# A change to a kernel

A Trainium2 kernel in raw Bass. Each change is traced through the code before it is run; then its result is given, and at the end why.

## The inputs

From the reference program:

~~~python
kernel_name = 'mk_seq_postln_d1_jaxref_r8_7190a7'
_drawn_inputs = setup_inputs
def setup_inputs(seed: int=0):
    np.random.seed(seed)
    _w = jnp.asarray
    def _L0_attn_setup():
        import jax, jax.numpy as jnp
        import numpy as np
        B, T, C, H = (2, 256, 128, 16)
        R = 32
        LORA_SCALE = 0.5
        HD = C // H
        def lora_linear(x, w, b, la, lb):
            return x @ w.T + b + LORA_SCALE * (x @ la.T @ lb.T)
        key = jax.random.key(seed)
        ks = jax.random.split(key, 8)
        std = 0.02
        return {'x': jax.random.normal(ks[0], (B, T, C), jnp.float32), 'w_attn': jax.random.normal(ks[1], (3 * C, C), jnp.float32) * std, 'b_attn': jnp.zeros((3 * C,), jnp.float32), 'la_attn': jax.random.normal(ks[2], (R, C), jnp.float32) * std, 'lb_attn': jax.random.normal(ks[3], (3 * C, R), jnp.float32) * std, 'w_proj': jax.random.normal(ks[4], (C, C), jnp.float32) * std, 'b_proj': jnp.zeros((C,), jnp.float32), 'la_proj': jax.random.normal(ks[5], (R, C), jnp.float32) * std, 'lb_proj': jax.random.normal(ks[6], (C, R), jnp.float32) * std}
    _L0_attn_in = _L0_attn_setup()
    def _L0_ffn_setup():
        import jax, jax.numpy as jnp
        import numpy as np
        NUM_EXPERTS = 8
        TOP_K = 2
        B, T, D, F = (4, 256, 128, 352)
        key = jax.random.key(seed)
        ks = jax.random.split(key, 5)
        return {'x': jax.random.normal(ks[0], (B, T, D), dtype=jnp.float32), 'router_w': jax.random.normal(ks[1], (D, NUM_EXPERTS), dtype=jnp.float32) * 0.02, 'gate_proj': jax.random.normal(ks[2], (NUM_EXPERTS, D, F), dtype=jnp.float32) * 0.02, 'up_proj': jax.random.normal(ks[3], (NUM_EXPERTS, D, F), dtype=jnp.float32) * 0.02, 'down_proj': jax.random.normal(ks[4], (NUM_EXPERTS, F, D), dtype=jnp.float32) * 0.02}
    _L0_ffn_in = _L0_ffn_setup()
    _d = {'L0_attn_x': _L0_attn_in['x'], 'L0_attn_w_attn': _L0_attn_in['w_attn'], 'L0_attn_b_attn': _L0_attn_in['b_attn'], 'L0_attn_la_attn': _L0_attn_in['la_attn'], 'L0_attn_lb_attn': _L0_attn_in['lb_attn'], 'L0_attn_w_proj': _L0_attn_in['w_proj'], 'L0_attn_b_proj': _L0_attn_in['b_proj'], 'L0_attn_la_proj': _L0_attn_in['la_proj'], 'L0_attn_lb_proj': _L0_attn_in['lb_proj'], 'L0_ffn_router_w': _L0_ffn_in['router_w'], 'L0_ffn_gate_proj': _L0_ffn_in['gate_proj'], 'L0_ffn_up_proj': _L0_ffn_in['up_proj'], 'L0_ffn_down_proj': _L0_ffn_in['down_proj']}
    _x0 = _d['L0_attn_x']
    _d['L0_attn_x'] = jax.random.normal(jax.random.fold_in(jax.random.key(seed), 1), (4, 512, 128), dtype=_x0.dtype)
    del _x0
    return _d
def setup_inputs(seed=0):
    import zlib
    import numpy as np
    out = dict(_drawn_inputs(seed))
    spreads = {'L0_attn_b_attn': (0.0, 0.398), 'L0_attn_b_proj': (0.0, 0.1)}
    factors = {'L0_attn_w_attn': 8.0,
     'L0_attn_la_attn': 8.0,
     'L0_attn_lb_attn': 8.0,
     'L0_attn_la_proj': 8.0,
     'L0_attn_lb_proj': 8.0,
     'L0_ffn_router_w': 8.0,
     'L0_ffn_gate_proj': 8.0,
     'L0_ffn_up_proj': 8.0,
     'L0_ffn_down_proj': 8.0}
    for name, (base, spread) in spreads.items():
        noise = np.random.default_rng([zlib.crc32(name.encode()), seed]).standard_normal(out[name].shape)
        drawn = base * np.exp(spread * noise) if base else spread * noise
        out[name] = jnp.asarray(drawn.astype(out[name].dtype))
    for name, factor in factors.items():
        out[name] = (out[name] * factor).astype(out[name].dtype)
    return out
~~~

## The kernel

This version passes the check below. Parts that the changes do not touch are left out, as marked.

~~~python
from contextlib import ExitStack
import math
import concourse.bass as bass
from concourse import mybir
ALU = mybir.AluOpType
ACT = mybir.ActivationFunctionType
F32 = mybir.dt.float32
BF16 = mybir.dt.bfloat16
I32 = mybir.dt.int32
U32 = mybir.dt.uint32
AX_X = mybir.AxisListType.X
P = 128
def causal_attention_then_top2_experts(
    nc: bass.Bass,
    x: bass.AP, w_attn: bass.AP, b_attn: bass.AP, la_attn: bass.AP, lb_attn: bass.AP,
    w_proj: bass.AP, b_proj: bass.AP, la_proj: bass.AP, lb_proj: bass.AP,
    router_w: bass.AP, gate_proj: bass.AP, up_proj: bass.AP, down_proj: bass.AP,
    out: bass.AP, parts_scratch: bass.AP, rows_scratch: bass.AP, chosen_scratch: bass.AP,
):
    B, T, C = x.shape
# ... lines 21 to 24 left out
    SCALE = float(D) ** -0.5
# ... lines 26 to 28 left out
    F = gate_proj.shape[2]
    TOKENS = B * T
# ... lines 31 to 41 left out
    FC = [(c, min(P, F - c)) for c in range(0, F, P)]
    NFC = len(FC)
    REGION = TOKENS + 2 * P
    MAX_TILES = TOKENS // P
    ET = (2 * TOKENS + E * (P - 1)) // P
    def sure_tiles(batches):
        return -(-(2 * batches * T - E * (P - 1)) // P)
    TILES_FROM = (0, sure_tiles(B - 2), sure_tiles(B - 1), ET)
    PHASES = len(TILES_FROM) - 1
    OLD_TILES = (2 * (B - 1) * T + E * (P - 1)) // P
    LISTS = 2 * E
    ROW = C + 2
# ... lines 54 to 60 left out
    with ExitStack() as ctx:
# ... lines 62 to 80 left out
        identf = sb("identf", [P, P])
        identb = sb("identb", [P, P], BF16)
        before = sb("before", [P, P], BF16)
# ... lines 84 to 159 left out
        counts = sb("counts", [P, PHASES, E])
# ... lines 161 to 170 left out
        ends = sb("ends", [P, LISTS])
        tile_no = sb("tile_no", [P, ET, 1])
        past = reuse((ET - TILES_FROM[PHASES - 1]) * LISTS)
        pastn = reuse((ET - TILES_FROM[PHASES - 1]) * LISTS)
        expert_f = sb("expert_f", [P, ET])
        first_f = sb("first_f", [P, ET])
        behind = sb("behind", [P, ET])
        expert_of = sb("expert_of", [P, ET], I32)
        row_of = sb("row_of", [P, ET], I32)
        fill_f = sb("fill_f", [P, E])
        fill_row = sb("fill_row", [P, E], I32)
        region_f = sb("region_f", [P, E])
        fill = sb("fill", [P, 2, ROW])
        GUW = sb("GUW", [P, E, 2, F])
        DW = sb("DW", [P, E, NFC, C])
        up_front = GUW[:, 0:E // 2].rearrange("p e w f -> p (e w f)")
        up_back = GUW[:, E // 2:E].rearrange("p e w f -> p (e w f)")
        down_flat = DW[:, :, :, :].rearrange("p e k c -> p (e k c)")
        early_parts, late_parts = parts_in(early[:, 0:2 * PARTS * T]), parts_in(down_flat[:, 0:2 * PARTS * T])
        parts = [early_parts[:, 0], early_parts[:, 1], late_parts[:, 0], late_parts[:, 1]]
        values = up_front[:, 0:B * T].rearrange("p (b t) -> p b t", b=B)
        qk = up_back[:, 0:4 * T].rearrange("p (b s t) -> p b s t", b=2, s=2)
        taken = [0]
# ... lines 194 to 203 stand in the diff
        xg, ys = old_stacks(Qs, ET, ROW), old_stacks(Ks, ET, C)
        back_halves = [stack[:, QPB * (B - 1):G].rearrange("p g c t -> p (g c t)").bitcast(F32)
                       .rearrange("p (b j t c) -> p b j t c", b=B // 2, j=2, t=TB) for stack in (Qs, Ks)]
        def back(b, j, t0=0, t1=TB):
            return back_halves[b % 2][:, b // 2, j, t0:t1]
        slot = [pb(f"slot{i}", [P, 2 * T]) for i in range(3)]
        pvo = pb("pvo", [P, T])
        misc = pb("misc", [P, T])
        def bank(b):
            return misc[:, :] if b < B - 1 else slot[2][:, T:2 * T]
        lb_loaded, w_loaded, la_loaded, late_loaded, bqk_loaded = sem("lb_loaded"), sem("w_loaded"), sem("la_loaded"), sem("late_loaded"), sem("bqk_loaded")
        x_loaded = [sem(f"x_loaded{b}") for b in range(B)]
        consts_ready, ident_ready, ident0, mask_ready = sem("consts_ready"), sem("ident_ready"), sem("ident0"), sem("mask_ready")
        ones_ready, masks_loaded = sem("ones_ready"), sem("masks_loaded")
        ones_loaded = [sem(f"ones_loaded{b}") for b in range(B)]
        weights_full, weights_out = sem("weights_full"), sem("weights_out")
        xT_full, xT_out = sem("xT_full"), sem("xT_out")
        q_full, k_full, v_full = sem("q_full"), sem("k_full"), sem("v_full")
        qk_out, v_out = sem("qk_out"), sem("v_out")
        split_rest, values_out = sem("split_rest"), sem("values_out")
        late_rest, late_mid = sem("late_rest"), sem("late_mid")
        high_out, mid_out, low_out = ([sem(f"{part}_out{s}") for s in range(2)] for part in ("high", "mid", "low"))
        stacks_loaded = [sem(f"stacks_loaded{b}") for b in range(B)]
# ... lines 227 to 243 left out
        shift1_ready, residual_done, prefix_read = sem("shift1_ready"), sem("residual_done"), sem("prefix_read")
# ... lines 245 to 248 left out
        tables_ready = [sem(f"tables_ready{p}") for p in range(PHASES)]
# ... lines 250 to 252 left out
        xgT_full, xgT_ready = sem("xgT_full"), sem("xgT_ready")
        gate_full, gu_full, silu_done, h_ready = sem("gate_full"), sem("gu_full"), sem("silu_done"), sem("h_ready")
        weights_ready, y_full, ys_ready = sem("weights_ready"), sem("y_full"), sem("ys_ready")
# ... lines 256 to 268 left out
        def s_view(n, i, at):
            return slot[n][:, :].rearrange("p (c k) -> p c k", c=2)[:, :, at:at + (i + 1) * HALF]
        def t_view(u, n):
            kb, _, heads = T_UNITS[u]
            return slot[n][:, :].rearrange("p (a c k) -> p a c k", a=2, k=[512, 512, 256, 128][kb])[:, :, 0:heads // 2, 0:PW[kb]]
# ... lines 274 to 280 left out
        PIECES = ((0, 1, 0, FIRST_CHANNELS), (1, QPB, FIRST_CHANNELS, P))
        KEYS_HIGH = sum(part == 0 for part in K_PARTS)
        def stack_rows(eng, b, s, part):
            for e in range(PRODUCTS):
                if (Q_PARTS, K_PARTS)[s][e] == part:
                    eng.dma_start((Qs, Ks)[s][e:P:BLOCK, QPB * b:QPB * (b + 1)].rearrange("p g c t -> p (g c t)"),
                                  parts[b][:, s, part, :]).then_inc(stacks_loaded[b], 16)
        def first_rows(eng, s, part, piece, loaded):
            g0, g1, n0, n1 = PIECES[piece]
            for e in range(PRODUCTS):
                if (Q_PARTS, K_PARTS)[s][e] == part:
                    eng.dma_start((Qs, Ks)[s][e:P:BLOCK, g0:g1].rearrange("p g c t -> p (g c t)"),
                                  parts[0][n0:n1, s, part, :]).then_inc(loaded, 16)
        def wait_first_group(eng):
            eng.wait_ge(first_loaded, 16 * (2 * PRODUCTS - KEYS_HIGH))
            eng.wait_ge(keys_loaded[0], 16 * KEYS_HIGH)
        def wait_other_groups(eng):
            eng.wait_ge(stacks_loaded[0], 16 * (2 * PRODUCTS - KEYS_HIGH))
            eng.wait_ge(keys_loaded[1], 16 * KEYS_HIGH)
        def free_rows(a):
            return slice(HALF * a + PRODUCTS, HALF * a + PRODUCTS + BLOCK * PARTS, BLOCK)
        def clear_stacks(eng, b):
            for stack in (Qs, Ks):
# ... lines 304 to 311 stand in the diff
        def _(sp):
            sp.dma_start(X[:, 0:TB, :], x_tiles[:, 0:TB, :]).then_inc(x_loaded[0], 16)
            sp.dma_start(LB[:, 0:3, :], lb_attn.rearrange("(j p) r -> p j r", p=P)).then_inc(lb_loaded, 16)
            sp.dma_start(WA[:, :, :], w_attn.rearrange("(j p) c -> p j c", p=P)).then_inc(w_loaded, 16)
            sp.dma_start(LA[:, 0, :], la_attn).then_inc(la_loaded, 16)
            for b in range(1, B):
                sp.dma_start(X[:, b * TB:(b + 1) * TB, :], x_tiles[:, b * TB:(b + 1) * TB, :]).then_inc(x_loaded[b], 16)
                if b == 1:
                    for s in range(2):
                        for _, _, n0, n1 in PIECES:
                            sp.dma_start(bqkf[n0:n1, s:s + 1], b_attn[s * C + n0:s * C + n1].rearrange("(g a d) -> a d g", a=2, d=D),
                                         allow_slow_non_contiguous=True).then_inc(bqkf_loaded, 16)
            def load_parts(b, s):
                sp.wait_ge(cleared[b], 1)
                sp.wait_ge(high_out[s], b + 1)
                stack_rows(sp, b, s, 0)
                sp.wait_ge(*((mid_out[s], b + 1) if b < 2 else (late_mid, 2 * (b - 2) + s + 1)))
                stack_rows(sp, b, s, 1)
                sp.wait_ge(low_out[s], b + 1)
                stack_rows(sp, b, s, 2)
            def store_maxrows(g):
                sp.wait_ge(mT_copied, g + 1)
                for a in range(2):
                    sp.dma_start(Qs[free_rows(a), g].rearrange("e c (i q) -> e (c i) q", q=HALF),
                                 mT[:, g % 2, HALF * a:HALF * (a + 1)]).then_inc(maxrows[g % 2], 16)
            def load_expert(e):
                for w, src in enumerate((gate_proj, up_proj)):
                    sp.dma_start(GUW[:, e, w, :], src[e]).then_inc(experts_loaded, 16)
                full = F // P
                sp.dma_start(DW[:, e, 0:full, :], down_proj[e, 0:full * P, :].rearrange("(k p) c -> p k c", p=P)).then_inc(experts_loaded, 16)
                sp.dma_start(DW[0:F - full * P, e, full, :], down_proj[e, full * P:F, :]).then_inc(experts_loaded, 16)
# ... lines 343 to 371 left out
            def first_row(j):
                return sp.value_load(row_of[0:1, bass.ds(j, 1)], min_val=0, max_val=E * REGION - P)
            def load_rows(j):
                ring = j % RING
                at = first_row(j)
                if j >= RING:
                    sp.wait_ge(xg_loaded[ring], 16 * (j // RING))
                sp.dma_start(xg[:, j, :], rows_scratch[bass.ds(at, P), :]).then_inc(xg_loaded[ring], 16)
            sp.wait_ge(tables_ready[0], 1)
# ... lines 381 to 383 left out
            for j in range(TILES_FROM[1]):
                load_rows(j)
            sp.wait_ge(tables_ready[1], 1)
            sp.wait_ge(scattered[B - 2], 2 * TB * 16)
            for j in range(TILES_FROM[1], TILES_FROM[2] - E // 2):
                load_rows(j)
            sp.wait_ge(fills_ready, 1)
            for e in range(E):
                if e % 2 == 0:
                    load_rows(TILES_FROM[2] - E // 2 + e // 2)
                at = sp.value_load(fill_row[0:1, e:e + 1], min_val=e * REGION, max_val=e * REGION + TOKENS)
                sp.dma_start(rows_scratch[bass.ds(at, 2 * P), :].rearrange("(p a) c -> p (a c)", a=2),
                             fill[:, :, :].rearrange("p a c -> p (a c)")).then_inc(filled, 16)
            sp.wait_ge(tables_ready[2], 1)
            sp.wait_ge(scattered[B - 1], 2 * TB * 16)
            sp.wait_ge(filled, 16 * E)
            for j in range(TILES_FROM[2], ET):
# ... lines 401 to 406 left out
            for r in range(RING):
                sp.wait_ge(y_scattered[r], 16 * len(range(r, ET, RING)))
# ... lines 409 to 419 left out
        def _(pool):
            pool.dma_start(RW[:, :], router_w).then_inc(rw_loaded, 16)
            pool.memset(identf[:, :], 0.0).then_inc(ident0, 1)
# ... lines 423 to 425 left out
            pool.affine_select(out=identf[:, :], in_=identf[:, :], compare_op=ALU.not_equal, fill=1.0,
# ... lines 427 to 437 left out
            pool.tensor_copy(identb[:, :], identf[:, :]).then_inc(consts_ready, 1)
            for h in range(2):
                other = slice(HALF * (1 - h), HALF * (2 - h))
                pool.tensor_copy(swap[:, HALF * h:HALF * (h + 1)], identf[:, other])
# ... lines 442 to 472 left out
            pool.iota(tile_no[:, :, :], pattern=[[1, ET], [0, 1]], base=0, channel_multiplier=0,
# ... lines 474 to 535 left out
            def scatter_rows(b, n):
# ... lines 537 to 541 left out
                pool.indirect_dma_start(rows_scratch, bass.IndirectOffsetOnAxis(place[:, b % 2, j, t:t + 1], 0),
                                        rows[:, b % 2, j, t, :], None).then_inc(scattered[b], 16)
            def gates(b):
# ... lines 545 to 555 left out
                pool.tensor_tensor(second, first, egap[:, :], ALU.mult).then_inc(gates_done, 1)
# ... lines 557 to 643 left out
            pool.wait_ge(exp_done, NU * (G - 1) + 3)
            scatter_rows(B - 2, 1)
            pool.wait_ge(exp_done, NU * (G - 1) + 5)
            scatter_rows(B - 2, 2)
            pool.wait_ge(exp_done, NU * G)
            scatter_rows(B - 2, 3)
            for tile in range(4):
                pool.wait_ge(gate_full, tile + 1)
                scatter_rows(B - 2, 4 + tile)
            def scatter_results(j):
                ring = j % RING
                pool.wait_ge(ys_ready, j + 1)
                if j >= RING:
                    pool.wait_ge(y_scattered[ring], 16 * (j // RING))
                pool.indirect_dma_start(chosen_scratch, bass.IndirectOffsetOnAxis(xg[:, j, C:C + 1].bitcast(U32), 0),
                                        ys[:, j, :], None, bounds_check=2 * TOKENS - 1,
                                        oob_is_err=False).then_inc(y_scattered[ring], 16)
            inverse_deviation(B - 1)
            scatter_results(0)
            number_rows(B - 1)
            for j in range(1, FIRST_RESULTS - 2):
                scatter_results(j)
            gates(B - 1)
            for j in range(FIRST_RESULTS - 2, FIRST_RESULTS):
# ... lines 668 to 674 stand in the diff
                    scatter_rows(B - 1, r)
            scattered_results = FIRST_RESULTS
            for n in range(at + 4, ET + 1):
                pool.wait_ge(ys_ready, n)
                for _ in range(2 if n % 3 == 0 else 1):
                    if scattered_results < n:
                        scatter_results(scattered_results)
                        scattered_results += 1
            for j in range(scattered_results, ET):
                scatter_results(j)
            def last_deviation(n, b, t0, t1):
                pool.wait_ge(stats_ready, B + n + 1)
                pool.tensor_scalar(veps2[:, b, t0:t1], mv2[:, b, t0:t1, 1], EPS, None, ALU.add).then_inc(veps_ready, 1)
                pool.wait_ge(veps_ready, B + n + 1)
                pool.tensor_tensor(rstd2[:, b, t0:t1], veps2[:, b, t0:t1], minus_half[:, t0:t1], ALU.pow).then_inc(rstd_ready, 1)
            for b in range(B - 1):
                last_deviation(b, b, 0, TB)
            last_deviation(B - 1, B - 1, 0, TB // 2)
            last_deviation(B, B - 1, TB // 2, TB)
        @block.scalar
        def _(act):
            act.dma_start(LB[:, 3, :], lb_proj).then_inc(lb_loaded, 16)
            for s in range(2):
# ... lines 698 to 703 left out
            def copy_xT(b):
                act.wait_ge(xT_full, b + 1)
                if b >= 2:
                    act.wait_ge(v_full, b - 1)
                act.activation(xT[:, b % 2, :], misc[:, :], ACT.Copy).then_inc(xT_out, 1)
# ... lines 709 to 713 left out
            def copy_values(b, src):
                act.wait_ge(v_full, b + 1)
                act.activation(values[:, b, :], src, ACT.Copy).then_inc(values_out, 1)
            def clear_second():
                act.wait_ge(ident0, 2)
                for stack in (Qs, Ks):
                    flat = stack[:, QPB:2 * QPB].rearrange("p g c t -> p (g c t)").bitcast(F32)
                    last = act.activation(flat, pick[:, 0:1].broadcast_to([P, QPB * T]), ACT.Copy)
                last.then_inc(cleared[1], 1)
            copy_xT(0)
            clear_second()
            copy_xT(1)
            act.wait_ge(bqk_loaded, 32)
            act.wait_ge(bqkf_loaded, 64)
            copy_high(0, 0, slot[0][:, 0:T])
            copy_high(0, 1, slot[0][:, T:2 * T])
            copy_high(1, 0, slot[2][:, 0:T])
            copy_high(1, 1, slot[2][:, T:2 * T])
            copy_values(0, slot[1][:, T:2 * T])
            copy_values(1, slot[1][:, 0:T])
            act.wait_ge(weights_full, 3)
            act.activation(WPT[:, :], pvo[:, 0:C], ACT.Copy).then_inc(proj_weights, 1)
            copy_xT(2)
            copy_high(2, 0, pvo[:, :])
            copy_high(2, 1, misc[:, :])
            copy_values(2, pvo[:, :])
            copy_xT(3)
            copy_high(3, 0, pvo[:, :])
            def copy_mT(g):
                act.wait_ge(mT_full, g + 1)
                act.activation(mT[:, g % 2, :], misc[0:MAX_ROWS, 0:P], ACT.Copy).then_inc(mT_copied, 1)
            def copy_pv(g):
# ... lines 746 to 748 left out
                act.activation(pvs[:, :], pvo[:, :], ACT.Copy).then_inc(pvs_copied, 1)
            def copy_yT(b):
                act.wait_ge(fT_full, b + 1)
                act.activation(yT[:, :], bank(b), ACT.Copy).then_inc(fT_out, 1)
            def normed(b):
# ... lines 754 to 756 left out
                for t in range(TB):
                    last = act.activation(rows[:, b % 2, 0, t, 0:C], XR[:, t, :], ACT.Identity, bias=shift1[:, t:t + 1], scale=rstd[:, t:t + 1])
                last.then_inc(x1_ready, 1)
            def copy_x1(b):
                act.wait_ge(x1T_full, b + 1)
                act.activation(x1T[:, :], bank(b), ACT.Copy).then_inc(x1T_out, 1)
            def copy_scores(b):
                act.wait_ge(router_full, b + 1)
                act.activation(sc[:, :, :].rearrange("p t e -> p (t e)"), bank(b)[:, 0:TB * E], ACT.Copy).then_inc(scores_copied, 1)
            def copy_mid(n):
                b, s = 2 + n // 2, n % 2
                act.wait_ge(late_rest, n + 1)
                act.activation(parts[b][:, s, 1, :], qk[:, b - 2, s, :], ACT.Copy).then_inc(late_mid, 1)
# ... lines 770 to 772 left out
            def exp(g, u):
# ... lines 774 to 777 left out
                act.activation(p_view(g % 2, kb)[:, h0:h0 + heads, :].rearrange("p (c a) q -> p a c q", a=2), t_view(u, k_slot(g, u)), ACT.Exp,
                               scale=SCALE).then_inc(exp_done, 1)
# ... lines 780 to 791 left out
                if g >= 1:
                    copy_pv(g - 1)
                if g + 1 < G:
                    copy_mT(g + 1)
                exp(g, 2)
                if 1 <= g <= 4:
                    copy_mid(g - 1)
                if k == 2 and b >= 0 and g < G - 2:
                    copy_scores(b)
                exp(g, 3)
                exp(g, 4)
                if g == G - 2:
                    exp_gap(b)
                exp(g, 5)
                if k == 1 and b >= 0:
                    normed(b)
            copy_mT(0)
            copy_high(3, 1, pvo[:, :])
            copy_values(3, misc[:, :])
            act.wait_ge(low_out[0], 2)
            act.wait_ge(low_out[1], 2)
            for g in range(G):
                step(g)
# ... lines 815 to 828 stand in the diff
                if s < ET:
                    silu(s)
                if s == 1:
                    copy_yT(B - 1)
                if s == 4:
# ... lines 834 to 841 stand in the diff
                for t in range(TB if b < B - 1 else TB // 2):
                    tile = X[:, b * TB + t, :]
                    last = act.activation(tile, tile, ACT.Identity, bias=shift2[:, b, t:t + 1], scale=rstd2[:, b, t:t + 1])
                last.then_inc(norm2, 1)
            act.wait_ge(rows_done, 1)
            for j in range(2):
                act.dma_start(back(B - 1, j, TB // 2, TB), chosen[j, B - 1, :, TB // 2:TB]).then_inc(late_back, 16)
            for b in range(B):
                normed2(b)
            half = slice(B * TB - TB // 2, B * TB)
            act.wait_ge(last_half, 1)
            act.dma_start(out_tiles[:, half, :], X[:, half, :]).then_inc(out_stored, 16)
        @block.vector
        def _(dve):
            chain = [0]
            def link(instruction):
                instruction.then_inc(dchain, 1)
                chain[0] += 1
                dve.wait_ge(dchain, chain[0])
            dve.memset(pvo[:, :], 0.0)
            clear_stacks(dve, 0)
            dve.memset(V9[:, :, :, :, D:D + 1], 1.0)
            dve.wait_ge(weights_full, 1)
            dve.tensor_scalar(lbT[:, :, :].rearrange("r j p -> r (j p)"), slot[1][0:LORA_R, 0:T], LORA_SCALE, None,
                              ALU.mult).then_inc(weights_out, 1)
            dve.wait_ge(weights_full, 2)
            for j in range(2):
                for _, _, n0, n1 in PIECES:
                    last = dve.tensor_copy(WTf[:, j, n0:n1].rearrange("p (a d g) -> p a d g", a=2, d=D),
                                           slot[2][:, j * C + n0:j * C + n1].rearrange("p (g a d) -> p a d g", a=2, d=D))
            last.then_inc(first_weights, 1)
            for j in range(2):
                dve.tensor_copy(WT[:, j, :].rearrange("p (a d g) -> p a d g", a=2, d=D),
                                slot[2][:, j * C:(j + 1) * C].rearrange("p (g a d) -> p a d g", a=2, d=D))
            dve.tensor_copy(WT[:, 2, :], slot[2][:, 2 * C:3 * C]).then_inc(weights_out, 1)
            def split(b, s, out):
                high, mid, low = (parts[b][:, s, e, :] for e in range(PARTS))
                dve.wait_ge(high_out[s], b + 1)
                dve.scalar_tensor_tensor(out=out, in0=slot[2 * b][:, s * T:(s + 1) * T], scalar=(bqk if b else bqkf)[:, s:s + 1], in1=high,
# ... lines 881 to 892 left out
            def row_max(g, u):
# ... lines 894 to 896 left out
                for i, at in S_UNITS[u]:
                    last = dve.tensor_reduce(negm[:, g % 2, :, i], s_view(q_slot(g, u), i, at), AX_X, ALU.max, negate=True)
                last.then_inc(max_done, 1)
            def normalize(g):
# ... lines 901 to 905 left out
                dve.tensor_tensor(Y[:, :, i * HQ * D:(i + 1) * HQ * D].rearrange("p t (h d) -> p t h d", h=HQ), v[:, :, :, 0:D],
                                  rl[:, :, :].rearrange("p t (h a) -> p t h a", a=1).broadcast_to([P, TB, HQ, D]),
                                  ALU.mult).then_inc(y_done, 1)
# ... lines 909 to 923 left out
            def shift_mean(b):
                dve.wait_ge(rstd_ready, b + 1)
                dve.scalar_tensor_tensor(out=shift1[:, :], in0=mv[:, :, 0], scalar=-1.0, in1=rstd[:, :],
                                         op0=ALU.mult, op1=ALU.mult).then_inc(shift1_ready, 1)
# ... lines 928 to 948 left out
            def rank_rows(b):
# ... lines 950 to 952 left out
                for j in range(2):
                    last = dve.tensor_tensor(ranks[:, j], hot[:, j], bank(b)[:, 0:TB * E].rearrange("p (t e) -> p t e", e=E), ALU.mult)
                last.then_inc(prefix_read, 1)
            def place_rows(b):
                dve.wait_ge(prefix_read, b + 1)
# ... lines 958 to 961 left out
                dve.scalar_tensor_tensor(out=place[:, b % 2], in0=topf[:, :, :], scalar=float(REGION), in1=rank[:, :, :],
                                         op0=ALU.mult, op1=ALU.add).then_inc(place_ready, 1)
# ... lines 964 to 968 left out
            def list_of(p):
                lists = E if p < PHASES - 1 else LISTS
                n = TILES_FROM[p + 1] - TILES_FROM[p]
# ... lines 972 to 974 left out
            def list_lengths(p):
                lists = list_of(p)[0]
                dve.wait_ge(counted, p + 1)
                link(whole_tiles(finish[:, lists - E:lists], p, P - 1 if p < PHASES - 1 else 0))
                dve.tensor_tensor(to_next[:, 0:lists], finish[:, 0:lists], starts[:, 1:lists + 1], ALU.subtract)
                link(dve.tensor_tensor(left[:, 0:lists], finish[:, 0:lists], starts[:, 0:lists], ALU.subtract))
            def list_ends(p):
                lists = list_of(p)[0]
                link(dve.tensor_tensor(products[:, 0:lists, 0:lists], lower[:, 0:lists, 0:lists],
                                       left[:, 0:lists].rearrange("p (a l) -> p a l", a=1).broadcast_to([P, lists, lists]), ALU.mult))
                link(dve.tensor_reduce(ends[:, 0:lists], products[:, 0:lists, 0:lists], AX_X, ALU.add))
            def lists_passed(p):
# ... lines 987 to 990 left out
                link(dve.tensor_tensor(pastn_p, past_p, over_tiles(to_next[:, 0:lists]), ALU.mult))
# ... lines 992 to 995 left out
            def tiles_firsts(p):
# ... lines 997 to 999 left out
                if lists == LISTS:
                    link(dve.tensor_scalar(behind_p, first_p, -1.0, finish[:, LISTS - 1:LISTS], ALU.mult, ALU.add))
                    link(dve.tensor_tensor(behind_p, behind_p, past_p[:, :, LISTS - 1], ALU.mult))
                    link(dve.tensor_tensor(first_p, first_p, behind_p, ALU.add))
            def tiles_rows(p):
                lists, n, past_p, _, expert_p, first_p, _ = list_of(p)
                first = TILES_FROM[p]
                if lists == LISTS:
                    link(dve.scalar_tensor_tensor(out=expert_p, in0=past_p[:, :, E - 1], scalar=-float(E), in1=expert_p,
                                                  op0=ALU.mult, op1=ALU.add))
                    link(dve.tensor_scalar(expert_p, expert_p, float(E - 1), None, ALU.min))
                link(dve.tensor_scalar(first_p, first_p, float(P), None, ALU.mult))
                dve.tensor_copy(expert_of[:, first:first + n], expert_p)
                dve.scalar_tensor_tensor(out=row_of[:, first:first + n], in0=expert_p, scalar=float(REGION), in1=first_p,
                                         op0=ALU.mult, op1=ALU.add).then_inc(tables_ready[p], 1)
            def lists_stopped(p):
                n = list_of(p)[1]
                link(dve.tensor_tensor(started[:, :], ends[:, 0:E], left[:, 0:E], ALU.subtract))
                link(dve.tensor_scalar(started[:, :], started[:, :], -1.0, float(n), ALU.mult, ALU.add))
# ... lines 1019 to 1027 left out
            def old_tiles():
                link(whole_tiles(finish[:, 0:E], PHASES - 2, 0))
                link(dve.tensor_copy(starts[:, E:LISTS], finish[:, 0:E]))
            def fills():
                link(dve.tensor_tensor(fill_f[:, :], counts[:, PHASES - 1], region_f[:, :], ALU.add))
# ... lines 1033 to 1054 left out
                    if u == 1 and k == 3 and b >= 0 and scores:
                        rank_rows(b)
                    if u == 3 and 1 <= g <= 4:
                        late_lows(g - 1)
            for g in range(2):
                for u in range(NU):
                    row_max(g, u)
            step(0)
            wait_first_group(dve)
            wait_other_groups(dve)
            dve.wait_ge(stacks_loaded[1], 16 * STACK_DMAS)
            for g in range(1, 4):
                step(g)
            dve.wait_ge(lists_ready, 1)
            for g in range(4, G - 2):
                step(g)
            tables(0)
            step(G - 2)
            lists_stopped(0)
            rank_rows(B - 2)
            place_rows(B - 2)
            tables(1)
            step(G - 1)
            lists_stopped(1)
# ... lines 1079 to 1107 stand in the diff
                    choose_two(B - 1)
                if s == 8:
                    fills()
                if s == 9:
                    list_lengths(PHASES - 1)
                if s == 10:
                    list_ends(PHASES - 1)
                if s == 11:
                    lists_passed(PHASES - 1)
                if s == 12:
                    tiles_lists(PHASES - 1)
                if s == 13:
                    tiles_firsts(PHASES - 1)
                if s == 14:
# ... lines 1122 to 1127 stand in the diff
                if s == 3:
                    shift_mean(B - 1)
                if s == 6:
                    mark_chosen(B - 1)
                if s == 7:
                    rank_rows(B - 1)
                    place_rows(B - 1)
            def add_results(b, t0, t1):
                for j in range(2):
                    tiles = X[:, b * TB + t0:b * TB + t1, :]
                    link(dve.tensor_tensor(tiles, tiles, back(b, j, t0, t1), ALU.add))
            def add_old(b):
                dve.wait_ge(back_loaded[b], 32)
                add_results(b, 0, TB)
                statistics(X[:, b * TB:(b + 1) * TB, :], mv2[:, b])
            def add_last(semaphore, t0, t1):
                b = B - 1
                dve.wait_ge(semaphore, 32)
                add_results(b, t0, t1)
                statistics(X[:, b * TB:(b + 1) * TB, :], mv2[:, b], t0, t1)
            def shift(b, t1=TB):
                dve.wait_ge(rstd_ready, B + b + 1)
                dve.scalar_tensor_tensor(out=shift2[:, b, 0:t1], in0=mv2[:, b, 0:t1, 0], scalar=-1.0, in1=rstd2[:, b, 0:t1],
# ... lines 1151 to 1156 stand in the diff
                if b:
                    shift(b - 1)
            add_last(back_loaded[B - 1], 0, TB // 2)
            shift(B - 2)
            add_last(late_back, TB // 2, TB)
            shift(B - 1, TB // 2)
            dve.wait_ge(rstd_ready, 2 * B + 1)
            for t in range(TB // 2, TB):
                tile = X[:, (B - 1) * TB + t, :]
                last = dve.tensor_scalar(tile, tile, mv2[:, B - 1, t, 0:1], rstd2[:, B - 1, t:t + 1], ALU.subtract, ALU.mult)
            last.then_inc(last_half, 1)
        @block.tensor
        def _(pe):
            def transpose_x(b):
                pe.wait_ge(x_loaded[b], 16)
                if b:
                    pe.wait_ge(xT_out, b)
                for t in range(TB):
                    last = pe.transpose(misc[:, t * P:(t + 1) * P], X[:, b * TB + t, :], identf[:, :])
                last.then_inc(xT_full, 1)
            pe.wait_ge(ident_ready, 1)
            transpose_x(0)
            pe.wait_ge(lb_loaded, 32)
            for j in range(4):
                last = pe.transpose(slot[1][0:LORA_R, j * P:(j + 1) * P], LB[:, j, :], identf[:, :])
            last.then_inc(weights_full, 1)
            pe.wait_ge(w_loaded, 16)
            for j in range(3):
                pe.matmul(slot[2][:, j * C:(j + 1) * C], WA[:, j, :], identf[:, :], start=(j == 0), stop=False, skip_group_check=True)
            pe.wait_ge(la_loaded, 16)
            pe.wait_ge(weights_out, 1)
            pe.matmul(slot[2][:, 0:3 * C], LA[:, 0, :], lbT[:, 0:3, :].rearrange("r j p -> r (j p)"), start=False, stop=True,
# ... lines 1189 to 1198 left out
            project_qk(0, 0, slot[0][:, 0:T])
            project_qk(0, 1, slot[0][:, T:2 * T])
            pe.wait_ge(weights_out, 2)
            pe.wait_ge(xT_out, 2)
            project_qk(1, 0, slot[2][:, 0:T])
            project_qk(1, 1, slot[2][:, T:2 * T])
            project_values(0, slot[1][:, T:2 * T])
            project_values(1, slot[1][:, 0:T])
            transpose_x(2)
            pe.wait_ge(late_loaded, 16 * LATE_DMAS)
            pe.matmul(pvo[:, 0:C], WP[:, :], identf[:, :], start=True, stop=False, skip_group_check=True)
            pe.matmul(pvo[:, 0:C], LA[:, 1, :], lbT[:, 3, :], start=False, stop=True, skip_group_check=True).then_inc(weights_full, 1)
# ... lines 1211 to 1216 left out
            def scores_q(g, u):
                for n, (i, at) in enumerate(S_UNITS[u]):
                    v = s_view(q_slot(g, u), i, at)
# ... lines 1220 to 1222 left out
                for i, at in S_UNITS[u]:
                    v = s_view(q_slot(g, u), i, at)
# ... lines 1225 to 1246 left out
            def transpose_max(g):
                pe.wait_ge(mparts_ready, g + 1)
                first, second = (mparts[:, g % 2, MAX_ROWS * c:MAX_ROWS * (c + 1)] for c in range(2))
                pe.matmul(misc[0:MAX_ROWS, 0:P], first, identb[:, :], start=True, stop=False, skip_group_check=True)
                pe.matmul(misc[0:MAX_ROWS, 0:P], second, swap[:, :], start=False, stop=True, skip_group_check=True).then_inc(mT_full, 1)
            def weighted_values(g, kb):
# ... lines 1253 to 1258 left out
                for h in range(HQ):
                    last = pe.matmul(pvo[32 * h:32 * h + D + 1, kb * P:T], V9[:, g, kb, h, :], p_view(g % 2, kb)[:, h, :],
# ... lines 1261 to 1263 left out
            def transpose_pv(g):
                pe.wait_ge(pvs_copied, g + 1)
                for t in range(TB):
                    last = pe.transpose(bank(g // QPB if g == G - 1 else 0)[:, t * P:(t + 1) * P], pvs[:, t * P:(t + 1) * P], identf[:, :])
                last.then_inc(yT_full, 1)
            def transpose_y(b):
                pe.wait_ge(y_done, QPB * b + QPB)
                for t in range(TB):
                    last = pe.transpose(bank(b)[:, t * P:(t + 1) * P], Y[:, t, :], identf[:, :])
# ... lines 1273 to 1278 left out
            def transpose_x1(b):
                pe.wait_ge(x1_ready, b + 1)
                for t in range(TB):
                    last = pe.transpose(bank(b)[:, t * P:(t + 1) * P], rows[:, b % 2, 0, t, 0:C], identf[:, :])
# ... lines 1283 to 1302 left out
            def step(g):
# ... lines 1304 to 1346 left out
                if k == 3 and ended:
                    pe.wait_ge(prefix_read, b + 1)
# ... lines 1349 to 1402 left out
            def last_step(g, b):
# ... lines 1404 to 1415 left out
                pe.wait_ge(prefix_read, b + 1)
# ... lines 1417 to 1428 left out
            project_qk(2, 0, pvo[:, :])
            project_qk(2, 1, misc[:, :])
            wait_first_group(pe)
            pe.wait_ge(ones_loaded[0], 32)
            for g in range(2):
                for u in range(NU):
# ... lines 1435 to 1446 left out
                    if n == 1:
                        pe.wait_ge(qk_out, 1)
                        project_values(2, pvo[:, :])
                        pe.wait_ge(qk_out, 2)
                        transpose_x(3)
                    if n == NU:
                        pe.wait_ge(values_out, 3)
                        pe.wait_ge(xT_out, 4)
                        project_qk(3, 0, pvo[:, :])
                    if n == NU + 2:
                        transpose_max(0)
                    if n == NU + 3:
                        pe.wait_ge(qk_out, 3)
                        project_qk(3, 1, pvo[:, :])
                    if n == NU + 5:
                        pe.wait_ge(mT_copied, 1)
                        project_values(3, misc[:, :])
            for g in range(G - 2):
                if g % 4 == 0:
                    pe.wait_ge(v_out, g // 4 + 1)
                if g % 4 == 2:
                    pe.wait_ge(stacks_loaded[(g + 2) // 4], 16 * STACK_DMAS)
                    pe.wait_ge(ones_loaded[(g + 2) // 4], 32)
                if g == 0:
                    pe.wait_ge(qk_out, 4)
                    pe.wait_ge(values_out, B)
                if g == 4:
                    pe.wait_ge(lists_ready, 1)
                step(g)
            next_to_last_step(G - 2, B - 2)
            last_step(G - 1, B - 2)
# ... lines 1478 to 1515 stand in the diff
                    transpose_pv(G - 1)
                if s == 2:
                    project(B - 1)
                if s == 5:
                    transpose_x1(B - 1)
# ... lines 1521 to 1532 stand in the diff
                    route(B - 1)
            pe.wait_ge(experts_loaded, 16 * 4 * E)
            weighted_values(G - 1, 1)
            pe.wait_ge(tables_ready[0], 1)
            pe.wait_ge(y_done, G - 1)
            transpose_rows(0)
            weighted_values(G - 1, 2)
            weighted_values(G - 1, 3)
            expert_steps(expert_step)
_INS = ['L0_attn_x', 'L0_attn_w_attn', 'L0_attn_b_attn', 'L0_attn_la_attn', 'L0_attn_lb_attn', 'L0_attn_w_proj',
        'L0_attn_b_proj', 'L0_attn_la_proj', 'L0_attn_lb_proj', 'L0_ffn_router_w', 'L0_ffn_gate_proj',
        'L0_ffn_up_proj', 'L0_ffn_down_proj']
_OUTS = [((4, 512, 128), 'float32')]
def kernel(**inputs):
    import numpy as _np
    import concourse.bacc as _bacc
    from concourse import mybir as _mybir
    from concourse.bass_utils import run_bass_kernel_spmd as _run
    nc = _bacc.Bacc("TRN2", target_bir_lowering=False, num_devices=1)
    arrays, args = {}, []
    for name in _INS:
        a = _np.ascontiguousarray(inputs[name])
        arrays[f"in_{name}_dram"] = a
# ... lines 1556 to 1565 left out
~~~

## The check

Each version is built for the chip and then run in the instruction-level simulator with its race detector on. The run must end, and the outputs must be finite and agree with the reference within bounds. A version can fail by a data race, a semaphore race, a deadlock, NaN or inf, wrong values, a read of memory that it has not written, or a refusal by the build. The simulator fills memory that was never written with NaN and refuses most reads of bytes that still belong to an earlier tile.

## Change 1, to the kernel above

~~~diff
--- before.py
+++ after.py
@@ -194,10 +194,11 @@
         def take(n):
             taken[0] += n
             return free_p[:, taken[0] - n:taken[0]]
-        xgT = take(2 * P).rearrange("p (n t) -> p n t", n=2)
-        GU_now = take(2 * 2 * F).rearrange("p (n w f) -> p n w f", n=2, w=2)
-        sg = take(2 * NFC * P).rearrange("p (n f) -> p n f", n=2)
-        hid = take(2 * NFC * P).rearrange("p (n f) -> p n f", n=2)
+        DEEP = 3
+        xgT = take(DEEP * P).rearrange("p (n t) -> p n t", n=DEEP)
+        GU_now = take(DEEP * 2 * F).rearrange("p (n w f) -> p n w f", n=DEEP, w=2)
+        sg = take(DEEP * NFC * P).rearrange("p (n f) -> p n f", n=DEEP)
+        hid = take(DEEP * NFC * P).rearrange("p (n f) -> p n f", n=DEEP)
         def old_stacks(stack, n, width):
             flat = stack[:, 0:QPB * (B - 1)].rearrange("p g c t -> p (g c t)").bitcast(F32)
             return flat[:, 0:n * width].rearrange("p (n c) -> p n c", n=n)
@@ -304,8 +305,21 @@
                 last = eng.memset(stack[:, QPB * b:QPB * (b + 1)].rearrange("p g c t -> p (g c t)").bitcast(I32), 0)
             last.then_inc(cleared[b], 1)
         FIRST_RESULTS = 6
+        TWO_RESULTS = 10
+        def rows_bank(j):
+            return (misc, slot[2])[j % 2][:, 0:P]
+        def result_bank(j):
+            return slot[2][:, T:T + C] if j >= TWO_RESULTS and j % 2 else pvo[:, 0:C]
+        def bank_before(j):
+            odd = j >= TWO_RESULTS and j % 2
+            return max((r for r in range(j) if bool(r >= TWO_RESULTS and r % 2) == bool(odd)), default=-1)
+        def rows_in_step(s):
+            late = TILES_FROM[PHASES - 1]
+            if s + 2 == late:
+                return ()
+            return tuple(j for j in ((late, s + 2) if s + 1 == late else (s + 2,)) if j < ET)
         def expert_steps(step):
-            for s in range(ET + 1):
+            for s in range(ET + 2):
                 step(s)
         block = ctx.enter_context(nc.Block())
         @block.sync
@@ -668,7 +682,7 @@
                 scatter_results(j)
             scatter_rows(B - 1, 0)
             scatter_rows(B - 1, 1)
-            at = FIRST_RESULTS + 2
+            at = FIRST_RESULTS + 1
             for n, rows_ in ((0, (2,)), (1, (3, 4)), (2, (5,)), (3, (6, 7))):
                 pool.wait_ge(ys_ready, at + n)
                 for r in rows_:
@@ -815,14 +829,13 @@
             act.activation(shift2[:, 0, 0:1], bqk[:, 0:1], ACT.Silu)
             copy_pv(G - 1)
             def silu(s):
-                two = s % 2
                 act.wait_ge(gate_full, s + 1)
-                if s >= 2:
-                    act.wait_ge(h_ready, s - 1)
-                act.activation(sg[:, two, :], slot[two][:, 0:NFC * P], ACT.Silu).then_inc(silu_done, 1)
+                if s >= DEEP:
+                    act.wait_ge(h_ready, s - DEEP + 1)
+                act.activation(sg[:, s % DEEP, :], slot[s % 2][:, 0:NFC * P], ACT.Silu).then_inc(silu_done, 1)
             def weigh(j):
                 act.wait_ge(y_full, j + 1)
-                act.activation(ys[:, j, :], pvo[:, 0:C], ACT.Copy, scale=xg[:, j, C + 1:C + 2]).then_inc(ys_ready, 1)
+                act.activation(ys[:, j, :], result_bank(j), ACT.Copy, scale=xg[:, j, C + 1:C + 2]).then_inc(ys_ready, 1)
             def expert_step(s):
                 if s == 6:
                     copy_scores(B - 1)
@@ -834,8 +847,8 @@
                     normed(B - 1)
                 if s == 5:
                     copy_x1(B - 1)
-                if s >= 1:
-                    weigh(s - 1)
+                if s >= 2:
+                    weigh(s - 2)
             expert_steps(expert_step)
             def normed2(b):
                 act.wait_ge(shift_ready, b + 1)
@@ -1079,29 +1092,27 @@
             old_tiles()
             def copy_xT(j):
                 dve.wait_ge(xgT_full, j + 1)
-                if j >= 2:
-                    dve.wait_ge(gu_full, j - 1)
-                dve.tensor_copy(xgT[:, j % 2, :], misc[:, 0:P]).then_inc(xgT_ready, 1)
+                if j >= DEEP:
+                    dve.wait_ge(gu_full, j - DEEP + 1)
+                dve.tensor_copy(xgT[:, j % DEEP, :], rows_bank(j)).then_inc(xgT_ready, 1)
             def copy_weights(j):
                 if j == 0:
                     dve.wait_ge(experts_loaded, 16 * 4 * E)
                 if j in TILES_FROM:
                     dve.wait_ge(tables_ready[TILES_FROM.index(j)], 1)
                 e = dve.value_load(expert_of[0:1, bass.ds(j, 1)], min_val=0, max_val=E - 1)
-                if j >= 2:
-                    dve.wait_ge(gu_full, j - 1)
-                dve.tensor_copy(GU_now[:, j % 2], GUW[:, bass.ds(e, 1), :, :].rearrange("p e w f -> p (e w) f")).then_inc(weights_ready, 1)
+                if j >= DEEP:
+                    dve.wait_ge(gu_full, j - DEEP + 1)
+                dve.tensor_copy(GU_now[:, j % DEEP], GUW[:, bass.ds(e, 1), :, :].rearrange("p e w f -> p (e w) f")).then_inc(weights_ready, 1)
             def hidden(s):
-                two = s % 2
                 dve.wait_ge(silu_done, s + 1)
                 dve.wait_ge(gu_full, s + 1)
-                if s >= 2:
-                    dve.wait_ge(y_full, s - 1)
-                dve.tensor_tensor(hid[:, two, :], slot[two][:, T:T + NFC * P], sg[:, two, :], ALU.mult).then_inc(h_ready, 1)
+                if s >= DEEP:
+                    dve.wait_ge(y_full, s - DEEP + 1)
+                dve.tensor_tensor(hid[:, s % DEEP, :], slot[s % 2][:, T:T + NFC * P], sg[:, s % DEEP, :], ALU.mult).then_inc(h_ready, 1)
             def expert_step(s):
-                if s + 1 < ET:
-                    copy_xT(s + 1)
-                    copy_weights(s + 1)
+                for j in rows_in_step(s):
+                    copy_weights(j)
                 if s == 0:
                     normalize(G - 1)
                 if s == 6:
@@ -1122,6 +1133,8 @@
                     tiles_rows(PHASES - 1)
                 if s < ET:
                     hidden(s)
+                for j in rows_in_step(s):
+                    copy_xT(j)
                 if s == 2:
                     residual(B - 1)
                     deviations(B - 1)
@@ -1151,6 +1164,8 @@
                                          op0=ALU.mult, op1=ALU.mult).then_inc(shift_ready, 1)
             copy_weights(0)
             copy_xT(0)
+            copy_weights(1)
+            copy_xT(1)
             expert_steps(expert_step)
             for b in range(B - 1):
                 add_old(b)
@@ -1478,38 +1493,36 @@
             def transpose_rows(j):
                 ring = j % RING
                 pe.wait_ge(xg_loaded[ring], 16 * (j // RING + 1))
-                if j >= 1:
-                    pe.wait_ge(xgT_ready, j)
-                pe.transpose(misc[:, 0:P], xg[:, j, 0:C], identf[:, :]).then_inc(xgT_full, 1)
+                if j >= 2:
+                    pe.wait_ge(xgT_ready, j - 1)
+                pe.transpose(rows_bank(j), xg[:, j, 0:C], identf[:, :]).then_inc(xgT_full, 1)
             def gate_up(s):
-                two = s % 2
+                n, three = s % 2, s % DEEP
                 pe.wait_ge(xgT_ready, s + 1)
                 if s >= 2:
                     pe.wait_ge(h_ready, s - 1)
                 pe.wait_ge(weights_ready, s + 1)
                 for w, full in enumerate((gate_full, gu_full)):
                     for k, (f0, fn) in enumerate(FC):
-                        last = pe.matmul(slot[two][0:fn, w * T + k * P:w * T + (k + 1) * P], GU_now[:, two, w, f0:f0 + fn], xgT[:, two, :],
+                        last = pe.matmul(slot[n][0:fn, w * T + k * P:w * T + (k + 1) * P], GU_now[:, three, w, f0:f0 + fn], xgT[:, three, :],
                                          start=True, stop=True)
                     last.then_inc(full, 1)
             def down(j, e):
                 pe.wait_ge(h_ready, j + 1)
-                if j >= 1:
-                    pe.wait_ge(ys_ready, j)
+                if bank_before(j) >= 0:
+                    pe.wait_ge(ys_ready, bank_before(j) + 1)
+                if j == TWO_RESULTS or j == TWO_RESULTS + 1:
+                    pe.wait_ge(prefix_read, B)
                 for k, (f0, fn) in enumerate(FC):
-                    last = pe.matmul(pvo[:, 0:C], hid[0:fn, j % 2, k * P:(k + 1) * P], DW[0:fn, bass.ds(e, 1), k, :].rearrange("p e c -> p (e c)"),
+                    last = pe.matmul(result_bank(j), hid[0:fn, j % DEEP, k * P:(k + 1) * P], DW[0:fn, bass.ds(e, 1), k, :].rearrange("p e c -> p (e c)"),
                                      start=(k == 0), stop=(k == NFC - 1))
                 last.then_inc(y_full, 1)
             def expert_number(j):
                 return pe.value_load(expert_of[0:1, bass.ds(j, 1)], min_val=0, max_val=E - 1)
             experts = {}
             def expert_step(s):
-                if s + 1 == TILES_FROM[1]:
-                    pe.wait_ge(tables_ready[1], 1)
                 if s == 0:
-                    experts[0] = expert_number(0)
-                if s + 1 < ET:
-                    transpose_rows(s + 1)
+                    transpose_rows(1)
                 if s < ET:
                     gate_up(s)
                 if s == 0:
@@ -1521,12 +1534,14 @@
                 if s == 7:
                     pe.wait_ge(scores_copied, B)
                     count_before(B - 1)
-                if s + 1 < ET:
-                    if s + 1 == TILES_FROM[2]:
-                        pe.wait_ge(tables_ready[2], 1)
-                    experts[s + 1] = expert_number(s + 1)
-                if s >= 1:
-                    down(s - 1, experts[s - 1])
+                for j in rows_in_step(s):
+                    transpose_rows(j)
+                if 1 <= s <= ET:
+                    if s - 1 in TILES_FROM:
+                        pe.wait_ge(tables_ready[TILES_FROM.index(s - 1)], 1)
+                    experts[s - 1] = expert_number(s - 1)
+                if s >= 2:
+                    down(s - 2, experts[s - 2])
                 if s == 1:
                     transpose_y(B - 1)
                 if s == 5:
~~~

### Trace

1. The hunks, in order.
- H1: `xgT`, `GU_now`, `sg`, `hid` go from 2 to `DEEP = 3` slots, carved by `take` from `free_p`.
- H2: new `rows_bank` (PSUM `misc[:, 0:P]` or `slot[2][:, 0:P]`), `result_bank` (`pvo` or `slot[2][:, T:T + C]`), `bank_before`, `rows_in_step`; steps run to `ET + 1`.
- H3: pool `at` goes from 8 to 7 (`ys_ready` thresholds).
- H4, H5: `silu` uses `sg[s % 3]`; `weigh` reads `result_bank`, lag 2.
- H6 to H8: DVE `copy_xT`, `copy_weights`, `hidden` on three slots; copies follow `rows_in_step`; two tiles in the prologue.
- H9, H10: PE transposes into `rows_bank`, `down` into `result_bank` with lag 2, table waits moved.

2. Numbers. T = 512, E = 8, F = 352, `FC` = 128, 128, 96. `ET` = (4096 + 1016) // 128 = 39. `sure_tiles(2)` = ceil(1032/128) = 9, `sure_tiles(3)` = ceil(2056/128) = 17, so `TILES_FROM` = (0, 9, 17, 39). `rows_in_step`: s=0 gives (2,), s=14 (16,), s=15 (), s=16 (17, 18), s=36 (38,), s=37 onward (). With the prologue each j in 0..38 appears once, ascending, on both PE and DVE.

3. H1 space. Per slot 128 + 704 + 384 + 384 = 1600 elements; `take` grows from 3200 to 4800. The definition and size of `free_p` are left out, so neither bounds nor its earlier tenants can be judged. Under the new names every slot is written before its read: `xgT[j % 3]` and `GU_now[j % 3]` by DVE before `xgT_ready`/`weights_ready` reach j+1, `sg` before `silu_done`, `hid` before `h_ready`.

4. PSUM banks. `slot[2]` is [P, 1024] fp32: columns 0:512 are one 2 KiB bank (A), 512:1024 the next (B). The Trainium skill, "PSUM — Partial Sum Buffer", says two engines on one bank and quadrant collide whatever the columns, so guarding goes by bank. `rows_bank(odd)` is A; `result_bank(odd ≥ 11)` and `bank(B - 1)` are B. A and B do not collide with each other.

5. First write to A: `transpose_rows(1)` at PE step 0. Is the earlier reader of A finished? Attention scores go through `slot[n]` (`s_view`, `t_view`), read by `row_max` and `exp`. Before it PE runs `weighted_values(G - 1, 1..3)`, which read the `p_view` data that `exp` writes; their waits, and `q_slot`/`k_slot`, are left out. The printed lines show the transpose issued after the last `weighted_values`, and nothing printed reads A later except `copy_xT`. No fault is shown here.

6. Transpose ring. `transpose_rows(j)` waits `xgT_ready ≥ j - 1`, so `copy_xT(j - 2)`, the last reader of the same bank, is complete. j=2: ≥1, copy 0 read `misc`. j=18: ≥17, copy 16. j=38: ≥37, copy 36. `copy_xT(j)` waits `xgT_full ≥ j + 1` and `gu_full ≥ j - 2`: `gate_up(j - 3)` has read `xgT[j % 3]`. `copy_weights(j)` has the same wait for `GU_now`. Both hazards are closed by those lines.

7. `sg`, `hid`, `slot[0/1]`. `silu(s)` waits `h_ready ≥ s - 2`, so `hidden(s - 3)` has read `sg[s % 3]`. `hidden(s)` waits `y_full ≥ s - 2`, so `down(s - 3)` has read `hid[s % 3]`. `gate_up(s)` keeps `h_ready ≥ s - 1`: `hidden(s - 2)` is done and had waited `silu_done`, freeing both banks of `slot[s % 2]`.

8. Result banks. `bank_before`: j=1→0, j=10→9, j=11→-1, j=12→10, j=13→11, j=38→36. Each waits `ys_ready ≥ r + 1`, the `weigh` that last read the bank. `down(0)` into `pvo`: `copy_pv(G - 1)` on ACT precedes `silu(0)`, and PE's `transpose_pv(G - 1)` at step 0 waits `pvs_copied ≥ G`, ahead of `down(0)` at step 2.

9. `down(11)` into B, step 13. Earlier readers of B in the last batch's chain: `copy_yT`, `copy_x1`, `copy_scores`, `residual`, `normalize`, and last `rank_rows(B - 1)`, which increments `prefix_read` to 4. The line `pe.wait_ge(prefix_read, B)` covers it; `scores_copied ≥ B` was waited at step 7, and the others precede in PE's write chain on B. Each group opens with `start=(k == 0)`, and only bank B's bits are cleared, so A is untouched. `weigh` reading PSUM on ACT is legal.

10. Table reads. `expert_number(s - 1)` waits `tables_ready` at 0, 9, 17. DVE `copy_weights(9)` at step 7 waits `tables_ready[1]`, incremented by `tables(1)` earlier. `copy_weights(17)` at step 16 waits `tables_ready[2]`, incremented by DVE at step 14. A load for tile 17 two steps ahead would fall at step 15; `rows_in_step` defers it to 16. No self-wait.

11. Engine cycle in steady state. PE step s: `gate_up(s)` needs copies of tile s (DVE step s-2) and `hidden(s - 2)`; `transpose_rows(s + 2)` needs copy s; `down(s - 2)` needs `weigh(s - 3)` at most (ACT step s-1, needing `down(s - 3)`). DVE step s: `copy_weights(s + 2)` needs `gate_up(s - 1)`, `hidden(s)` needs `silu(s)` and `down(s - 3)`, `copy_xT(s + 2)` needs PE step s. All waits point to the same or earlier steps. Prologue: `copy_xT(1)` needs `transpose_rows(1)`, first in PE step 0, waiting only on `xg_loaded`.

12. The last batch's chain. `transpose_y` at PE step 1 needs `normalize` at DVE step 0, after `copy_weights(2)`, which has no wait. `residual` at DVE step 2 follows `copy_xT(4)`; PE step 2 issues `project` before that transpose. `normed` at ACT step 4 needs `shift_mean` (DVE step 3), which needs pool's `inverse_deviation`, preceded by `gate_full ≥ 4` (PE step 3). DVE step 3 `hidden(3)` and `copy_xT(5)` are satisfied in PE step 3, which does not need `normed`. `choose_two` and `mark_chosen` at step 6 follow `copy_scores`, first in ACT step 6, fed by `route` in PE step 5.

13. Does pool block the chain? `number_rows` follows `scatter_results(0)` (`ys_ready ≥ 1`, ACT step 2). `gates(B - 1)` follows `ys_ready ≥ 4`, `weigh(3)` at ACT step 5, needing `down(3)` at PE step 5 after `transpose_x1`; reachable. Results 4, 5 need `weigh(5)` at ACT step 7, `down(5)` at PE step 7 after `count_before`, whose waits are left out; `gates` is already issued by then. Row scatters wait `ys_ready` 7..10; 10 is `weigh(9)` at ACT step 11. Nothing before PE step 16 needs `scattered[B - 1]`, so SP loads tile 17 in time.

14. Pool tail. `range(11, 40)` waits up to `ys_ready ≥ 39`, the total from `weigh(0..38)` at steps 2..40. The bound `scattered_results < n` keeps each scatter behind its `weigh`. Counts: `down` and `weigh` 39 each, `silu`, `hidden` 39 each.

15. PE step 16: `gate_up(16)`, then transposes 17 (A, needs copy 15) and 18 (`misc`, needs copy 16, DVE step 14), then `down(14)`. DVE step 16: `copy_weights(17)` needs `gu_full ≥ 15`, `copy_weights(18)` ≥ 16; slot 18 % 3 = 0 was read by `gate_up(15)`, covered. `copy_xT` 17, 18 follow `hidden(16)`.

16. Weighing. No printed line leaves a hazard open or a wait unmet. The riskiest new access is `down(11)` into bank B, closed by `pe.wait_ge(prefix_read, B)`. The size of `free_p` and the first write to bank A rest on omitted lines. The forecast is a pass.

Verdict before the run: it passes the check (chance of passing: 69 in 100).

### Result

The version passed the check. It also gave the right result on a Trainium2 chip.

## Why change 1 passed

A near version failed with a data race:

~~~text
PsumBankConflict: PSUM bank conflict (core 0): DVE READ(misc) and the earlier PE WRITE(misc) both use PSUM bank 7, partitions 0-31, and nothing orders them: the earlier instruction is PE instruction #1797 and engine DVE is only synchronized with PE instructions through #1788.
Prior Instruction I-6289 :  PE Matmult wait:S[xg_loaded1]>=16 out=[dt.float32@misc_set+128:[[512, 128], [1, 128]]] in=[dt.float32@identf_set:[[128, 128], [1, 128]], dt.float32@Qs_set+130:[[8192, 128], [1, 128]]] start_tensor_calc=True stop_tensor_calc=True is_transpose=True tile_size=(128, 128) tile_position=(0, 0)  update:S[xgT_full]++1
[cut]
~~~

From that version to this one (the hunks that bear on the fault; 3 others are left out):

~~~diff
--- before.py
+++ after.py
@@ -306,9 +306,12 @@
             last.then_inc(cleared[b], 1)
         FIRST_RESULTS = 6
-        THREE_SLOTS = 10
-        def tile_slot(s):
-            return s % 2 if s < THREE_SLOTS else (s - THREE_SLOTS + 2) % 3
-        def slot_before(s):
-            return max((r for r in range(s) if tile_slot(r) == tile_slot(s)), default=-1)
+        TWO_RESULTS = 10
+        def rows_bank(j):
+            return (misc, slot[2])[j % 2][:, 0:P]
+        def result_bank(j):
+            return slot[2][:, T:T + C] if j >= TWO_RESULTS and j % 2 else pvo[:, 0:C]
+        def bank_before(j):
+            odd = j >= TWO_RESULTS and j % 2
+            return max((r for r in range(j) if bool(r >= TWO_RESULTS and r % 2) == bool(odd)), default=-1)
         def rows_in_step(s):
             late = TILES_FROM[PHASES - 1]
@@ -1092,5 +1095,5 @@
                 if j >= DEEP:
                     dve.wait_ge(gu_full, j - DEEP + 1)
-                dve.tensor_copy(xgT[:, j % DEEP, :], misc[:, j % 2 * P:(j % 2 + 1) * P]).then_inc(xgT_ready, 1)
+                dve.tensor_copy(xgT[:, j % DEEP, :], rows_bank(j)).then_inc(xgT_ready, 1)
             def copy_weights(j):
                 if j == 0:
@@ -1493,12 +1496,10 @@
                 if j >= 2:
                     pe.wait_ge(xgT_ready, j - 1)
-                pe.transpose(misc[:, j % 2 * P:(j % 2 + 1) * P], xg[:, j, 0:C], identf[:, :]).then_inc(xgT_full, 1)
+                pe.transpose(rows_bank(j), xg[:, j, 0:C], identf[:, :]).then_inc(xgT_full, 1)
             def gate_up(s):
-                n, three = tile_slot(s), s % DEEP
+                n, three = s % 2, s % DEEP
                 pe.wait_ge(xgT_ready, s + 1)
-                if s == THREE_SLOTS:
-                    pe.wait_ge(prefix_read, B)
-                if slot_before(s) >= 0:
-                    pe.wait_ge(h_ready, slot_before(s) + 1)
+                if s >= 2:
+                    pe.wait_ge(h_ready, s - 1)
                 pe.wait_ge(weights_ready, s + 1)
                 for w, full in enumerate((gate_full, gu_full)):
~~~

The change lets PE transpose tile j+1 while DVE still copies tile j: of the copies, `transpose_rows(j)` waits only for `xgT_ready, j - 1`, and only from j = 2 on, so `transpose_rows(1)` has no wait on `copy_xT(0)`. That is safe only if the two tiles sit in different PSUM banks. The deciding rule comes from the Trainium skill, "PSUM — Partial Sum Buffer": two engines on one bank and quadrant collide even at disjoint columns, and the message applies the same rule.

The line that keeps it right is `return (misc, slot[2])[j % 2][:, 0:P]`. Even tiles use `misc`, odd tiles the first bank of `slot[2]`, and the wait covers `copy_xT(j - 2)`, the last copy out of the same bank.

The near version alternated inside one bank: `misc[:, j % 2 * P:(j % 2 + 1) * P]`, and `misc` is 512 fp32 columns. The message's PE write is a transpose into `misc_set+128`, reading `Qs_set+130` (one `ROW` in) after `xg_loaded1>=16`: `transpose_rows(1)`. The unordered DVE read is likely `copy_xT(0)`, which waits only `xgT_full, 1`. In the original kernel `pe.wait_ge(xgT_ready, j)` protected the single bank.

How the near version placed the results of `down` is not printed; here `bank_before` waits by bank.

The trace in hindsight. The forecast was right. Steps 4 and 6 decided it: guarding by bank, with `xgT_ready ≥ j - 1` covering the same bank's last copy.

Step 5 holds on the printed lines: after the first transpose into A, no printed line but `copy_xT` reads that bank. Its safety rested on left-out `exp` waits. Step 6 skipped j=1, the pair that failed in the near version. Step 16 ranked `down(11)` riskiest; the near run points to `rows_bank`.

Steps 3, 9, 12 and 13 rested partly on left-out lines. The result settles the size of `free_p` and the first write to `slot[2][:, 0:P]`.

To carry over. When a change lets PE write one tile ahead of the engine that evacuates PSUM, check that consecutive tiles land in different 2 KiB banks, not just different columns, and that the wait covers the last reader of the same bank, starting with the first pair of tiles.
